# A change to a kernel

A Trainium2 kernel in Tile for eight cores. Each change is traced through the code before it is run; then its result is given, and at the end why.

## The inputs

From the reference program:

~~~python
kernel_name = 'mk_early_fusion_d1_tok_img512_r4_da41ed'
~~~

The reference program's inputs, by name, type and shape, before any split over the cores:

~~~text
x: bfloat16 [128, 3, 176, 208]
txt: bfloat16 [128, 32, 128]
L0_tok_W: bfloat16 [128, 768]
L0_tok_b: bfloat16 [128]
L0_tok_cls_token: bfloat16 [1, 1, 128]
L0_tok_pos_emb: bfloat16 [1, 144, 1]
L0_attn_We1: bfloat16 [128, 256]
L0_attn_be1: bfloat16 [256]
L0_attn_We2: bfloat16 [256, 128]
L0_attn_be2: bfloat16 [128]
L0_attn_Wk1: bfloat16 [128, 256]
L0_attn_bk1: bfloat16 [256]
L0_attn_Wk2: bfloat16 [256, 128]
L0_attn_bk2: bfloat16 [128]
L0_ffn_Wr: bfloat16 [128, 8]
L0_ffn_W1: bfloat16 [8, 128, 512]
L0_ffn_b1: bfloat16 [8, 512]
L0_ffn_W2: bfloat16 [8, 512, 128]
L0_ffn_b2: bfloat16 [8, 128]
~~~

## The kernel

This version passes the check below. Parts that the changes do not touch are left out, as marked.

~~~python
from concourse import mybir, bass
from concourse.libnrt import PhysicalAddress, logical_to_physical_core_id
from concourse.kernels.custom_comms.operand import remote_transfer, DstId, get_peer_info
BF = mybir.dt.bfloat16
F32 = mybir.dt.float32
FP = mybir.dt.float16
U32 = mybir.dt.uint32
ALU = mybir.AluOpType
ACTF = mybir.ActivationFunctionType
AX = mybir.AxisListType
GROUPS = [list(range(8))]
NB = 16
NP = 8
T = 176
H = 88
E = 8
J = 24
NT = 15
ROUNDS = 4
NEMB = 5
ORDER = [16, 12, 0, 8, 13, 9, 5, 1, 14, 10, 6, 2, 15, 7, 11, 3, 4]
SKEW = 4
CAP = 1024
def input_shard_spec():
    a = ("core_a", "core_b", "hbm")
    return {"x": (a, None, None, None), "txt": (a, None, None)}
def row_tiles(g):
    k, rho = divmod(g, 2)
    return (4 * k, 4 * k + 3) if rho == 0 else (4 * k + 1, 4 * k + 2)
def kernel(tc, ins, outs):
    nc = tc.nc
    x, txt, out = ins["x"], ins["txt"], outs[0]
    W, bias, cls, pos = (ins["L0_tok_" + n] for n in ("W", "b", "cls_token", "pos_emb"))
    We1, be1, We2, be2, Wk1, bk1, Wk2, bk2 = (
        ins["L0_attn_" + n] for n in ("We1", "be1", "We2", "be2", "Wk1", "bk1", "Wk2", "bk2"))
    Wr, W1, b1, W2, b2 = (ins["L0_ffn_" + n] for n in ("Wr", "W1", "b1", "W2", "b2"))
    PSUM = bass.MemoryType.PSUM
    pid = nc.partition_id()
    mm = nc.tensor.matmul
    import contextlib
    es = contextlib.ExitStack()
    with es:
        cp = es.enter_context(tc.tile_pool(name="const", bufs=1))
        ctile = lambda name, shape, dt: cp.tile(shape, dt, name=name)
        h2 = [ctile(f"h2_{k}", [H, 4, 128], F32) for k in range(NP)]
        xn2 = [ctile(f"xn2_{k}", [H, 4, 128], FP) for k in range(NP)]
# ... lines 47 to 53 left out
        identB = ctile("identB", [128, 128], BF)
# ... lines 55 to 60 left out
        pcol = ctile("pcol", [128, 2], F32)
        nc.gpsimd.iota(pcol[:], pattern=[[H, 2]], base=0, channel_multiplier=1, allow_small_or_imprecise_dtypes=True)
        m_e = ctile("m_e", [128, E], F32)
        nc.gpsimd.memset(m_e[:], 1.0)
        nc.gpsimd.affine_select(out=m_e[:], in_=m_e[:], pattern=[[-16, E]], compare_op=ALU.is_ge, fill=0.0, base=0, channel_multiplier=1)
        nc.gpsimd.affine_select(out=m_e[:], in_=m_e[:], pattern=[[16, E]], compare_op=ALU.is_ge, fill=0.0, base=15, channel_multiplier=-1)
        m_g = ctile("m_g", [128, 16], F32)
        nc.vector.tensor_reduce(out=m_g[:], in_=identF.rearrange("p (e g) -> p g e", e=E), axis=AX.X, op=ALU.add)
        m_eb = ctile("m_eb", [128, E], BF)
        nc.vector.tensor_copy(out=m_eb[:], in_=m_e[:])
        m_gb = ctile("m_gb", [128, 16], BF)
        nc.vector.tensor_copy(out=m_gb[:], in_=m_g[:])
        iot = ctile("iot", [96, T], F32)
        nc.gpsimd.iota(iot[:], pattern=[[1, T]], base=0, channel_multiplier=0, allow_small_or_imprecise_dtypes=True)
        iob = ctile("iob", [96, T], BF)
        nc.vector.tensor_copy(out=iob[:], in_=iot[:])
        fi = ctile("fi", [128, NT], F32)
        nc.gpsimd.iota(fi[:], pattern=[[1, NT]], base=1, channel_multiplier=0, allow_small_or_imprecise_dtypes=True)
        frac = ctile("frac", [128, ROUNDS, NT], F32)
        for r in range(ROUNDS):
            nc.vector.tensor_scalar(out=frac[:, r], in0=fi[:], scalar1=float(NT + 1) ** -(r + 1), scalar2=None, op0=ALU.mult)
        ones = ctile("ones", [128, 128], BF)
        nc.vector.memset(ones[:], 1.0)
        onesF = ctile("onesF", [128, 128], F32)
        nc.vector.memset(onesF[:], 1.0)
        aux = ctile("aux", [67, NP, 128], BF)
        nc.vector.memset(aux[64:67], 1.0)
# ... lines 88 to 94 left out
        nc.gpsimd.affine_select(out=sel[64:66, :, 0:144], in_=sel[64:66, :, 0:144], pattern=[[0, 2], [-1, 144]],
                                compare_op=ALU.is_ge, fill=0.0, base=1000, channel_multiplier=-1000)
        def wload(name, shape, dt, src, q):
            t = ctile(name, shape, dt)
            q.dma_start(out=t[:], in_=src)
            return t
        fp_ = es.enter_context(tc.tile_pool(name="ffn", bufs=1))
        ftile = lambda name, shape, dt: fp_.tile(shape, dt, name=name)
# ... lines 103 to 106 left out
        b2s = ctile("b2s", [128, E], F32)
        pmm = es.enter_context(tc.tile_pool(name="pmm", bufs=7, space=PSUM))
        plg = es.enter_context(tc.tile_pool(name="plg", bufs=1, space=PSUM))
        ab = contextlib.ExitStack()
        with ab:
            wp = ab.enter_context(tc.tile_pool(name="wp", bufs=2))
            w3 = ab.enter_context(tc.tile_pool(name="w3", bufs=3))
            w5 = ab.enter_context(tc.tile_pool(name="w5", bufs=4))
            xp = ab.enter_context(tc.tile_pool(name="xp", bufs=3))
            X = {}
            def load_x(k):
                t = xp.tile([96, 2, 2288], BF, name="X")
# ... lines 119 to 132 left out
            load_x(1)
            nc.gpsimd.dma_start(out=aux[0:64], in_=txt.rearrange("(k b) t d -> (b t) k d", b=2))
            nc.gpsimd.dma_start(out=aux[64:65], in_=bias[:].unsqueeze(0).unsqueeze(0).broadcast_to([1, NP, 128]))
            nc.gpsimd.dma_start(out=aux[65:66], in_=cls[0:1].broadcast_to([1, NP, 128]))
            nc.gpsimd.dma_start(out=sel[66:67, :, 0:144],
                                in_=pos[0:1, :, 0].unsqueeze(1).broadcast_to([1, 2, 144]))
            We1s = wload("We1s", [128, 256], BF, We1[:, :], nc.scalar)
            Wk1s = wload("Wk1s", [128, 256], BF, Wk1[:, :], nc.scalar)
            We2s = wload("We2s", [128, 2, 128], BF, We2.rearrange("(p c) d -> p c d", c=2), nc.scalar)
            Wk2s = wload("Wk2s", [128, 2, 128], BF, Wk2.rearrange("(p c) d -> p c d", c=2), nc.scalar)
            bvec = ctile("bvec", [128, 6], BF)
            nc.vector.memset(bvec[:], 0.0)
            nc.gpsimd.dma_start(out=bvec[:, 0:2], in_=be1[:].rearrange("(p c) -> p c", c=2))
            nc.gpsimd.dma_start(out=bvec[:, 2:4], in_=bk1[:].rearrange("(p c) -> p c", c=2))
            nc.gpsimd.dma_start(out=bvec[0:64, 4:6], in_=bk2[:].rearrange("(c p) -> p c", c=2))
            bv = ctile("bv", [128, 6], F32)
            nc.vector.tensor_copy(out=bv[:], in_=bvec[:])
            be2s = ctile("be2s", [128, 128], BF)
            nc.vector.memset(be2s[:], 0.0)
            nc.gpsimd.dma_start(out=be2s[0:1], in_=be2[:].unsqueeze(0))
            one0 = ctile("one0", [128, H], BF)
            nc.vector.memset(one0[:], 0.0)
            nc.vector.memset(one0[0:1], 1.0)
            WkP = ctile("WkP", [128, 2, 2, 128], BF)
            nc.vector.memset(WkP[:], 0.0)
            nc.vector.tensor_copy(out=WkP[:, :, :, 0:64], in_=Wk2s.rearrange("p c (q d) -> p c q d", q=2))
            Wrs = wload("Wrs", [128, E], BF, Wr[:, :], nc.gpsimd)
            WrG = ctile("WrG", [128, 16, 128], BF)
            nc.gpsimd.memset(WrG[:], 0.0)
            WrGf = WrG.rearrange("p g m -> p (g m)")
            for e in range(E):
                n = 15 * 129 + 1
                nc.gpsimd.tensor_copy(out=WrGf[:, e * 16:e * 16 + n:129],
                                      in_=Wrs[:, e:e + 1].broadcast_to([128, 16]))
            wps = pmm.tile([96, 8, 128], BF, name="mm")
            Wv = Wsb.rearrange("d (p1 s j c) -> d s j c p1", p1=16, s=2, j=8, c=3)
# ... lines 169 to 179 left out
            LG = {}
            def rstd_of(mv):
                ln = w5.tile([H, 4], F32, name="ln")
                nc.scalar.activation(out=ln[:], in_=mv[:, :, 1], func=ACTF.Ln, bias=epsc[0:H])
                rs = w5.tile([H, 4], F32, name="rs")
                nc.scalar.activation(out=rs[:], in_=ln[:], func=ACTF.Exp, scale=-0.5)
                nm = w5.tile([H, 4], F32, name="nm")
                nc.vector.scalar_tensor_tensor(out=nm[:], in0=mv[:, :, 0], scalar=-1.0, in1=rs[:], op0=ALU.mult, op1=ALU.mult)
                return rs, nm
            def pair(k):
# ... lines 190 to 192 left out
                hT = pmm.tile([128, 2, T], F32, name="mm")
# ... lines 194 to 197 left out
                hTs = wp.tile([128, 2, 2, H], F32, name="hTs")
                nc.scalar.activation(out=hTs.rearrange("p b j t -> p b t j"), in_=hT.rearrange("p b (t j) -> p b t j", j=2), func=ACTF.Copy)
                yield
                h = pmm.tile([H, 4, 128], F32, name="mm")
                for i in range(4):
                    nc.tensor.transpose(h[:, i], hTs[:, i // 2, i % 2], identF[:])
                hb = w5.tile([H, 4, 128], F32, name="hb")
                nc.scalar.activation(out=hb[:], in_=h[:], func=ACTF.Copy)
                yield
                st = w5.tile([H, 4, 6], F32, name="st")
                mv = w5.tile([H, 4, 2], F32, name="mv")
# ... lines 209 to 215 left out
                xn = wp.tile([H, 4, 128], FP, name="xn")
# ... lines 217 to 220 left out
                xTp = pmm.tile([128, 4, H], FP, name="mm")
                for i in range(4):
                    nc.tensor.transpose(xTp[:, i], xn[:, i], identH[0:H, 0:H])
                xT = wp.tile([128, 4, H], FP, name="xT")
# ... lines 225 to 227 left out
                def mlp1(nm_, w, col):
                    hs = w3.tile([128, 2, 4, H], FP, name="hid" + nm_)
                    hid[nm_] = hs
                    for c in range(2):
                        hp = pmm.tile([128, 4, H], F32, name="mm")
                        mm(hp[:], lhsT=w[:, c::2], rhs=xT[:], start=True, stop=True)
                        if nm_ == "k" and c == 0:
                            nc.vector.tensor_scalar(out=hs[:, c], in0=hp[:], scalar1=bv[:, col + c:col + c + 1], scalar2=0.0,
                                                    op0=ALU.add, op1=ALU.max)
                        else:
                            nc.scalar.activation(out=hs[:, c], in_=hp[:], func=ACTF.Relu, bias=bv[:, col + c:col + c + 1])
                mlp1("k", Wk1s, 2)
                yield
                mlp1("e", We1s, 0)
                kq = []
                for q in range(2):
                    kp = pmm.tile([128, 4, H], F32, name="mm")
                    for c in range(2):
                        mm(kp[:], lhsT=WkP[:, c, q], rhs=hid["k"][:, c], start=(c == 0), stop=(c == 1))
                    ks = w3.tile([128, 4, H], FP, name=f"kq{q}")
                    if q == 0:
                        nc.vector.tensor_scalar(out=ks[:], in0=kp[:], scalar1=bv[:, 4 + q:5 + q], scalar2=None, op0=ALU.add)
                    else:
                        nc.scalar.activation(out=ks[:], in_=kp[:], func=ACTF.Identity, bias=bv[:, 4 + q:5 + q])
                    kq.append(ks)
                Ks, Qs = kq
                yield
                ep = pmm.tile([H, 4, 128], F32, name="mm")
                mm(ep[:], lhsT=one0[:], rhs=be2s[:].unsqueeze(1).broadcast_to([128, 4, 128]), start=True, stop=False)
                for i in range(4):
                    for c in range(2):
                        mm(ep[:, i], lhsT=hid["e"][:, c, i], rhs=We2s[:, c], start=False, stop=(i == 3 and c == 1))
                em = embs_bufs[k % NEMB]
                nc.scalar.activation(out=em[:, :, 0:128], in_=ep[:], func=ACTF.Copy)
                scs = []
                for bb in range(2):
                    sc = pmm.tile([H, 2, T], F32, name="mm")
                    scs.append(sc)
                    for jq in range(2):
                        mm(sc[:, jq], lhsT=Qs[:, 2 * bb + jq], rhs=Ks[:, 2 * bb:2 * bb + 2], start=True, stop=True)
                dgs, mxs = [], []
                for bb in range(2):
                    mx = w5.tile([H, 2], F32, name=f"mx{bb}")
# ... lines 271 to 273 left out
                for bb in range(2):
                    mx = mxs[bb]
                    dg = wp.tile([H, 2, H], BF, name=f"dg{bb}")
# ... lines 277 to 282 left out
                for bb in range(2):
                    sT = pmm.tile([H, 2, T], F32, name="mm")
# ... lines 285 to 287 left out
                    AT = wp.tile([H, 2, T], FP, name=f"AT{bb}")
# ... lines 289 to 291 left out
                for bb in range(2):
                    AT = ATs[bb]
                    ot = pmm.tile([H, 2, 129], F32, name="mm")
                    for jq in range(2):
                        for jk in range(2):
                            mm(ot[:, jq], lhsT=AT[:, jk, jq * H:(jq + 1) * H], rhs=em[:, 2 * bb + jk], start=(jk == 0), stop=(jk == 1))
                    rc = w5.tile([H, 2], F32, name=f"rc{bb}")
                    nc.vector.reciprocal(out=rc[:], in_=ot[:, :, 128])
                    for jq in range(2):
                        nc.vector.scalar_tensor_tensor(out=h2[k][:, 2 * bb + jq], in0=ot[:, jq, 0:128], scalar=rc[:, jq:jq + 1],
                                                       in1=hb[:, 2 * bb + jq], op0=ALU.mult, op1=ALU.add)
                yield
                st = w5.tile([H, 4, 6], F32, name="st2")
                mv = w5.tile([H, 4, 2], F32, name="mv2")
                for i in range(4):
                    nc.vector.bn_stats(out=st[:, i], in_=h2[k][:, i])
                for i in range(4):
                    nc.vector.bn_aggr(out=mv[:, i], in_=st[:, i])
                yield
                rs, nm = rstd_of(mv)
                yield
                for i in range(4):
                    if i < 3:
# ... lines 315 to 320 left out
                x2p = pmm.tile([128, 4, H], FP, name="mm")
                for i in range(4):
                    nc.tensor.transpose(x2p[:, i], xn2[k][:, i], identH[0:H, 0:H])
                x2T = wp.tile([128, 4, H], FP, name="x2T")
                nc.scalar.activation(out=x2T[:], in_=x2p[:], func=ACTF.Copy)
                yield
                if k % 4 == 0:
                    LG[k // 4] = plg.tile([128, T], F32, name="LG")
                if k == 4:
                    mm(LG[1][:], lhsT=identF[:], rhs=cand[0]["L"][0][:], start=True, stop=False)
                for rho in range(2):
                    g = 2 * k + rho
                    rhs = x2T[:, 0:4:3] if rho == 0 else x2T[:, 1:3]
                    mm(LG[k // 4][:], lhsT=WrG[:, g], rhs=rhs, start=(g == 0), stop=(g % 8 == 7))
            def load_ffn():
                nc.sync.dma_start(out=W1s[:], in_=W1.rearrange("e d f -> d e f"))
                nc.sync.dma_start(out=W2s[:], in_=W2.rearrange("e (p c) d -> p e c d", c=4))
                nc.sync.dma_start(out=b1b[:], in_=b1.rearrange("e (p c) -> p e c", c=4))
                nc.sync.dma_start(out=b2b[:], in_=b2[:, :])
            cand = [{}, {}]
            def cand_load(half):
                cd = cand[half]
                cd["L"] = [ftile(f"L{half}{r}", [128, T], F32) for r in range(3)]
                cd["V"] = ftile(f"V{half}", [128, J + 1], F32)
                cd["I"] = ftile(f"I{half}", [128, J], U32)
                nc.vector.tensor_copy(out=cd["L"][0][:], in_=LG[half][:])
            def cand_round(half, r):
                cd = cand[half]
                vs, cur = cd["V"][:, 8 * r:8 * r + 8], cd["L"][r]
                nc.vector.max(out=vs, in_=cur[:])
                if r + 1 < J // 8:
                    nc.vector.match_replace(out=cd["L"][r + 1][:], in_to_replace=vs, in_values=cur[:], imm_value=-3.0e38)
            def cand_index(half, r):
                cd = cand[half]
                nc.vector.max_index(out=cd["I"][:, 8 * r:8 * r + 8], in_max=cd["V"][:, 8 * r:8 * r + 8], in_values=cd["L"][r][:])
            def cand_send(half):
                cd = cand[half]
                idxb = cd["idx"] = ftile(f"idxb{half}", [128, J], BF)
                nc.vector.tensor_copy(out=idxb[:], in_=cd["I"][:])
                scratch = nc.dram_tensor(f"idx_scratch{half}", [128, J], BF)
                nc.sync.dma_start(out=scratch[:, :], in_=idxb[:])
                rep_ = cd["rep"] = ftile("idxrep", [H, E, 8 * J], BF)
                nc.sync.dma_start(out=rep_[:], in_=scratch.rearrange("(e g) j -> e (g j)", e=E)[:, half * 8 * J:(half + 1) * 8 * J]
                                  .unsqueeze(0).broadcast_to([H, E, 8 * J]))
                cd["P"] = [ftile(f"P{sx}", [H, E, 8, J], BF) for sx in range(2)]
                cd["XE"] = ftile(f"XE{half}", [128, E, 8, J], FP)
            def cand_onehot(half, sx):
                cd = cand[half]
                nc.vector.tensor_scalar(out=cd["P"][sx].rearrange("p e g j -> p (e g j)"), in0=cd["rep"].rearrange("p e n -> p (e n)"),
                                        scalar1=pcol[0:H, sx:sx + 1], scalar2=None, op0=ALU.is_equal)
            def cand_gather(half, g2):
                cd = cand[half]
                gp = pmm.tile([128, 2, E, J], F32, name="mm")
                for gg in range(2):
                    g = half * 8 + 2 * g2 + gg
                    for sx, i in enumerate(row_tiles(g)):
                        mm(gp[:, gg], lhsT=xn2[i // 4][:, i % 4], rhs=cd["P"][sx][:, :, 2 * g2 + gg], start=(sx == 0), stop=(sx == 1))
                o = cd["XE"][:, :, 2 * g2:2 * g2 + 2].rearrange("p e g j -> p g e j")
                if g2 % 2:
                    nc.scalar.activation(out=o, in_=gp[:], func=ACTF.Copy)
                else:
                    nc.vector.tensor_copy(out=o, in_=gp[:])
            icol = ftile("icol", [96, 2, 16], BF)
            Q = [ftile(f"Q{h_}", [96, 2, 8, T], BF) for h_ in range(2)]
            def index_columns(half):
                icp = pmm.tile([96, 2, 8], F32, name="mm")
                am = ftile(f"am{half}", [128, E, J], BF)
                nc.vector.tensor_tensor(out=am[:], in0=cand[half]["idx"][:].unsqueeze(1).broadcast_to([128, E, J]),
                                        in1=m_eb[:].unsqueeze(2).broadcast_to([128, E, J]), op=ALU.mult)
                for q in range(2):
                    mm(icp[:, q], lhsT=am[:, 4 * q:4 * q + 4].rearrange("p e j -> p (e j)"),
                       rhs=m_gb[:, 8 * half:8 * half + 8], start=True, stop=True)
                nc.vector.tensor_copy(out=icol[:, :, 8 * half:8 * half + 8], in_=icp[:])
            def scatter_onehot(half, q):
                nc.vector.tensor_tensor(out=Q[half][:, q], in0=iob[:].unsqueeze(1).broadcast_to([96, 8, T]),
                                        in1=icol[:, q, 8 * half:8 * half + 8].unsqueeze(2).broadcast_to([96, 8, T]), op=ALU.is_equal)
            def candidates_a():
                cand_load(0)
                for r in range(3):
                    cand_round(0, r)
                    cand_index(0, r)
                    if r < 2:
                        yield
                cand_send(0)
                yield
                index_columns(0)
                yield
                yield
                scatter_onehot(0, 0)
                yield
                yield
                scatter_onehot(0, 1)
                yield
                yield
                for sx in range(2):
                    cand_onehot(0, sx)
                    yield
                for g2 in range(4):
                    cand_gather(0, g2)
                    yield
            live = []
            tick, started = 0, 0
            EN = mybir.EngineType
            with tc.manual_schedule(engines={EN.PE, EN.Activation, EN.DVE, EN.Pool}):
                while live or started < NP:
                    if started < NP and tick % SKEW == 0:
                        live.append([pair(started), 0])
                        started += 1
                        if started == 6:
# ... lines 430 to 437 left out
        sp = es.enter_context(tc.tile_pool(name="sp", bufs=2))
        of = out.rearrange("(r b) (t two) d -> t r b (two d)", two=2, r=8)
        rp = es.enter_context(tc.tile_pool(name="rp", bufs=1))
        V = cand[1]["V"] = None
# ... lines 442 to 444 left out
        YT = [ftile(f"YT{h_}", [128, 8, E, J], BF) for h_ in range(2)]
        S = [ftile(f"S{c}", [H, 4, 256], BF) for c in range(4)]
        RV = ftile("RV", [128, J + 1], F32)
        RB = ftile("RB", [128, 3], F32)
        RET = ftile("RET", [128, 3], F32)
        hid_ = {}
        def ffn_in(half, e):
            Hs = hid_[half, e] = sp.tile([128, 4, 8 * J], BF, name="Hs")
            for c2 in range(2):
                hp = pmm.tile([128, 2, 8 * J], F32, name="mm")
                for cc_ in range(2):
                    mm(hp[:, cc_], lhsT=W1s[:, e, 2 * c2 + cc_::4], rhs=cand[half]["XE"][:, e].rearrange("p g j -> p (g j)"), start=True, stop=True)
                for cc_ in range(2):
                    c = 2 * c2 + cc_
                    nc.scalar.activation(out=Hs[:, c], in_=hp[:, cc_], func=ACTF.Gelu, bias=b1s[:, 4 * e + c:4 * e + c + 1])
        yps = {}
        def ffn_out(half, e):
            if e % 2 == 0:
                yps[half] = pmm.tile([128, 2, 8, J], F32, name="mm")
            yp = yps[half]
            for c in range(4):
                mm(yp[:, e % 2].rearrange("p g j -> p (g j)"), lhsT=W2s[:, e, c], rhs=hid_[half, e][:, c], start=(c == 0), stop=(c == 3))
            if e % 2:
                nc.vector.tensor_tensor(out=YT[half][:, :, e - 1:e + 1].rearrange("p g e j -> p e g j"), in0=yp[:],
                                        in1=b2s[:, e - 1:e + 1].unsqueeze(2).unsqueeze(3).broadcast_to([128, 2, 8, J]), op=ALU.add)
        Y = [ftile(f"Y{h_}", [96, 2, 8, 128], BF) for h_ in range(2)]
        wcol = ftile("wcol", [96, 2, 16], F32)
        def weigh(half, g4):
            tp = pmm.tile([96, 4, 2, 128], BF, name="mm")
            for gg in range(4):
                for q in range(2):
                    nc.tensor.transpose(tp[:, gg, q], YT[half][:, 4 * g4 + gg, 4 * q:4 * q + 4].rearrange("p e j -> p (e j)"), identB[:])
            g0 = 8 * half + 4 * g4
            nc.vector.tensor_tensor(out=Y[half][:, :, 4 * g4:4 * g4 + 4].rearrange("p q g d -> p g q d"), in0=tp[:],
                                    in1=wcol[:, :, g0:g0 + 4].rearrange("p q g -> p g q").unsqueeze(3).broadcast_to([96, 4, 2, 128]),
                                    op=ALU.mult)
        def scatter(k):
            half, c, kk = k // 4, k // 2, k % 2
            sc = pmm.tile([H, 4, 128], F32, name="mm")
            on_act = k in (5, 7)
            if on_act:
                mm(sc[:], lhsT=identF[0:H, 0:H], rhs=h2[k][:], start=True, stop=False)
            for rho in range(2):
                g = 2 * k + rho
                for sx, i in enumerate(row_tiles(g)):
                    for q in range(2):
                        mm(sc[:, i % 4], lhsT=Q[half][:, q, g % 8, sx * H:(sx + 1) * H], rhs=Y[half][:, q, g % 8], start=(q == 0 and not on_act), stop=(q == 1 and (not on_act or (rho == 1 and sx == 1))))
            o = S[c][:, 2 * kk:2 * kk + 2].rearrange("p b (j d) -> p (b j) d", j=2)
            if on_act:
                nc.scalar.activation(out=o, in_=sc[:], func=ACTF.Copy)
            else:
                nc.vector.tensor_tensor(out=o, in0=sc[:], in1=h2[k][:], op=ALU.add)
        def bracket():
            mmx = ftile("mmx", [128, 3], F32)
            nc.vector.tensor_copy(out=mmx[:, 0:2], in_=RV[:, 0:8:7])
            nc.vector.tensor_scalar(out=mmx[:, 2:3], in0=RV[:, 7:8], scalar1=-1.0, scalar2=None, op0=ALU.mult)
            mdg = ftile("mdg", [128, 3, 128], F32)
            nc.vector.tensor_tensor(out=mdg[:], in0=identF[:].unsqueeze(1).broadcast_to([128, 3, 128]),
                                    in1=mmx[:].unsqueeze(2).broadcast_to([128, 3, 128]), op=ALU.mult)
            mrow = plg.tile([128, 3, 128], F32, name="LG")
# ... lines 505 to 507 left out
            lo = ftile("lo", [128, 1], F32)
# ... lines 509 to 511 left out
            fst = ftile("fst", [128, ROUNDS, NT], F32)
# ... lines 513 to 515 left out
            em_ = ftile("em_", [128, 1], F32)
            nc.gpsimd.tensor_tensor(out=em_[:], in0=eul[:, 0:1], in1=xm[:], op=ALU.pow)
            return lo, fst, em_
        def search(r, lo, fst):
            cmp_ = sp.tile([128, NT, J], BF, name="cmp")
            nc.vector.scalar_tensor_tensor(out=cmp_[:], in0=RV[:, 0:J].unsqueeze(1).broadcast_to([128, NT, J]), scalar=lo[:],
                                           in1=fst[:, r].unsqueeze(2).broadcast_to([128, NT, J]), op0=ALU.subtract, op1=ALU.is_ge)
            cn = sp.tile([128, NT], BF, name="cn")
            with nc.allow_low_precision(reason="counts up to 24 are exact"):
                nc.vector.tensor_reduce(out=cn[:], in_=cmp_[:], axis=AX.X, op=ALU.add)
            cs = plg.tile([128, NT], F32, name="LG")
            mm(cs[:], lhsT=ones[:], rhs=cn[:], start=True, stop=True)
            return cs
        def narrow(r, cs, lo, fst):
            ge = sp.tile([128, NT], F32, name="ge")
            cnt = sp.tile([128, 1], F32, name="cnt")
            nc.vector.tensor_scalar(out=ge[:], in0=cs[:], scalar1=float(CAP) - 0.5, scalar2=0.0, op0=ALU.is_ge, op1=ALU.add,
                                    accum_out=cnt[:])
            nlo = sp.tile([128, 1], F32, name="nlo")
            nc.vector.scalar_tensor_tensor(out=nlo[:], in0=cnt[:], scalar=fst[:, r, 0:1], in1=lo[:], op0=ALU.mult, op1=ALU.add)
            return nlo
        with tc.manual_schedule(engines={EN.PE, EN.Activation, EN.DVE}):
            cand_load(1)
            V = cand[1]["V"]
# ... lines 540 to 544 left out
            bt = plg.tile([128, E], BF, name="LG")
# ... lines 546 to 561 left out
            ffn_in(0, 1)
            lo, fst, em_ = bracket()
            ffn_out(0, 0)
            ffn_in(0, 2)
            cs = search(0, lo, fst)
            ffn_out(0, 1)
            ffn_in(0, 3)
            lo = narrow(0, cs, lo, fst)
            se = ftile("se", [128, 1], F32)
            nc.vector.tensor_tensor(out=se[:], in0=em_[:], in1=RV[:, J:J + 1], op=ALU.mult)
            zs = plg.tile([128, 1], F32, name="LG")
            mm(zs[:], lhsT=onesF[:], rhs=se[:], start=True, stop=True)
            rz = ftile("rz", [128, 1], F32)
            ffn_out(0, 2)
            ffn_in(0, 4)
            cs = search(1, lo, fst)
            cand_onehot(1, 0)
            nc.vector.reciprocal(out=rz[:], in_=zs[:])
            ffn_out(0, 3)
            ffn_in(0, 5)
            lo = narrow(1, cs, lo, fst)
            nc.vector.tensor_tensor(out=RET[:, 0:1], in0=em_[:], in1=rz[:], op=ALU.mult)
            ffn_out(0, 4)
            ffn_in(0, 6)
            cs = search(2, lo, fst)
            cand_onehot(1, 1)
            ffn_out(0, 5)
            ffn_in(0, 7)
            lo = narrow(2, cs, lo, fst)
            for g2 in range(4):
                cand_gather(1, g2)
            ffn_out(0, 6)
            cs = search(3, lo, fst)
            ffn_out(0, 7)
            ffn_in(1, 0)
            lo = narrow(3, cs, lo, fst)
            nc.vector.tensor_copy(out=RET[:, 1:2], in_=lo[:])
            nc.vector.tensor_tensor(out=RET[:, 2:3], in0=RV[:, J - 1:J], in1=lo[:], op=ALU.is_ge)
            with tc.collective(replica_groups=GROUPS, shared_outs=[RB[:]], sems=1) as cc:
                inc = cc.remote_dma_broadcast_einops(RB[:], RET[:], remote_sem=cc.sems[0],
                                                     rearrange="R (S b) t -> S (R b) t", sizes={"b": 16})
                cc.wait_inc(cc.sems[0], inc, acquire=[RB[:]])
            Wl = ftile("Wl", [128, J], F32)
            nc.gpsimd.tensor_tensor(out=Wl[:], in0=eul[:], in1=xw[:], op=ALU.pow)
            index_columns(1)
            ffn_in(1, 1)
            ffn_out(1, 0)
            wsl = ftile("wsl", [128, J], F32)
            nc.vector.tensor_scalar(out=wsl[:], in0=V[:, 0:J], scalar1=RB[:, 1:2], scalar2=RB[:, 0:1], op0=ALU.is_ge, op1=ALU.mult)
            wv = ftile("wv", [128, J], F32)
            nc.vector.tensor_tensor(out=wv[:], in0=wsl[:], in1=Wl[:], op=ALU.mult)
            amw = ftile("amw", [128, E, J], F32)
            nc.vector.tensor_tensor(out=amw[:], in0=wv[:].unsqueeze(1).broadcast_to([128, E, J]),
                                    in1=m_e[:].unsqueeze(2).broadcast_to([128, E, J]), op=ALU.mult)
            wcp = plg.tile([96, 2, 16], F32, name="LG")
            for q in range(2):
                mm(wcp[:, q], lhsT=amw[:, 4 * q:4 * q + 4].rearrange("p e j -> p (e j)"), rhs=m_g[:], start=True, stop=True)
            nc.vector.tensor_copy(out=wcol[:], in_=wcp[:])
            weigh(0, 0)
            ffn_in(1, 2)
            ffn_out(1, 1)
            scatter(0)
            weigh(0, 1)
            scatter(1)
            ffn_in(1, 3)
            ffn_out(1, 2)
            scatter(2)
            scatter(3)
            ffn_in(1, 4)
            ffn_out(1, 3)
            ffn_in(1, 5)
            ffn_out(1, 4)
            scatter_onehot(1, 0)
            ffn_in(1, 6)
            ffn_out(1, 5)
            scatter_onehot(1, 1)
            ffn_in(1, 7)
            ffn_out(1, 6)
            ffn_out(1, 7)
            weigh(1, 0)
            weigh(1, 1)
            for k in range(4, 8):
                scatter(k)
        for c in range(4):
            R = rp.tile([H, 7, 4, 256], BF, name=f"R{c}")
            with tc.collective(replica_groups=GROUPS, shared_outs=[R[:]], sems=1, alternate_barrier_sems=True) as cc:
                for arm in tc.SwitchCoreId([EN.Pool, EN.SP], n=512):
                    me = arm.logical % 8
                    base = arm.logical - me
                    at = lambda r: PhysicalAddress.from_phys(logical_to_physical_core_id(base + r, arm.node_id_4), node_id=arm.node_id_4)
                    dst = at(0)
# ... lines 653 to 663 left out
~~~

## The check

Each version is built for the chip and then run in the instruction-level simulator with its race detector on. The run must end, and the outputs must be finite and agree with the reference within bounds. A version can fail by a data race, a semaphore race, a deadlock, NaN or inf, wrong values, a read of memory that it has not written, or a refusal by the build. The simulator fills memory that was never written with NaN and refuses most reads of bytes that still belong to an earlier tile. Tile gives a tile its slot at its first write; tiles of one tag take their slots in the order in which the code first writes them, while other ready work may be reordered; a deadlock over slots is found when the kernel is built. The race detector takes semaphore waits and drains, with what follows from them, as order. Queue order serves between TensorE's matmuls and transposes, except in the row-tile case below; on another engine it does not order a compute instruction's write after an earlier compute instruction's read, whatever the distance. It also counts as data races, when nothing orders them, two engines on one PSUM bank and 32-partition quadrant, reads included; two matmuls from different row tiles of one tiling mode into one bank and quadrant; and two Pool instructions in which different Q7 cores both read or both write the same 16 partitions, the cores being counted from each operand's start partition. A wait on an engine's compute instruction covers its earlier compute instructions. Most reads of SBUF or PSUM bytes last written under another tensor's name are refused, padding included.

## Change 1, to the kernel above

~~~diff
--- before.py
+++ after.py
@@ -17,6 +17,7 @@
 J = 24
 NT = 15
 ROUNDS = 4
+NKQ = 3
 NEMB = 5
 ORDER = [16, 12, 0, 8, 13, 9, 5, 1, 14, 10, 6, 2, 15, 7, 11, 3, 4]
 SKEW = 4
@@ -66,14 +67,6 @@
         nc.gpsimd.affine_select(out=m_e[:], in_=m_e[:], pattern=[[16, E]], compare_op=ALU.is_ge, fill=0.0, base=15, channel_multiplier=-1)
         m_g = ctile("m_g", [128, 16], F32)
         nc.vector.tensor_reduce(out=m_g[:], in_=identF.rearrange("p (e g) -> p g e", e=E), axis=AX.X, op=ALU.add)
-        m_eb = ctile("m_eb", [128, E], BF)
-        nc.vector.tensor_copy(out=m_eb[:], in_=m_e[:])
-        m_gb = ctile("m_gb", [128, 16], BF)
-        nc.vector.tensor_copy(out=m_gb[:], in_=m_g[:])
-        iot = ctile("iot", [96, T], F32)
-        nc.gpsimd.iota(iot[:], pattern=[[1, T]], base=0, channel_multiplier=0, allow_small_or_imprecise_dtypes=True)
-        iob = ctile("iob", [96, T], BF)
-        nc.vector.tensor_copy(out=iob[:], in_=iot[:])
         fi = ctile("fi", [128, NT], F32)
         nc.gpsimd.iota(fi[:], pattern=[[1, NT]], base=1, channel_multiplier=0, allow_small_or_imprecise_dtypes=True)
         frac = ctile("frac", [128, ROUNDS, NT], F32)
@@ -140,22 +133,25 @@
             Wk1s = wload("Wk1s", [128, 256], BF, Wk1[:, :], nc.scalar)
             We2s = wload("We2s", [128, 2, 128], BF, We2.rearrange("(p c) d -> p c d", c=2), nc.scalar)
             Wk2s = wload("Wk2s", [128, 2, 128], BF, Wk2.rearrange("(p c) d -> p c d", c=2), nc.scalar)
-            bvec = ctile("bvec", [128, 6], BF)
+            bvec = ctile("bvec", [128, 5], BF)
             nc.vector.memset(bvec[:], 0.0)
             nc.gpsimd.dma_start(out=bvec[:, 0:2], in_=be1[:].rearrange("(p c) -> p c", c=2))
             nc.gpsimd.dma_start(out=bvec[:, 2:4], in_=bk1[:].rearrange("(p c) -> p c", c=2))
-            nc.gpsimd.dma_start(out=bvec[0:64, 4:6], in_=bk2[:].rearrange("(c p) -> p c", c=2))
-            bv = ctile("bv", [128, 6], F32)
+            nc.gpsimd.dma_start(out=bvec[:, 4:5], in_=bk2[:].unsqueeze(1))
+            bv = ctile("bv", [128, 5], F32)
             nc.vector.tensor_copy(out=bv[:], in_=bvec[:])
-            be2s = ctile("be2s", [128, 128], BF)
-            nc.vector.memset(be2s[:], 0.0)
-            nc.gpsimd.dma_start(out=be2s[0:1], in_=be2[:].unsqueeze(0))
-            one0 = ctile("one0", [128, H], BF)
-            nc.vector.memset(one0[:], 0.0)
-            nc.vector.memset(one0[0:1], 1.0)
-            WkP = ctile("WkP", [128, 2, 2, 128], BF)
-            nc.vector.memset(WkP[:], 0.0)
-            nc.vector.tensor_copy(out=WkP[:, :, :, 0:64], in_=Wk2s.rearrange("p c (q d) -> p c q d", q=2))
+            be2b = ctile("be2b", [H, 128], BF)
+            nc.gpsimd.dma_start(out=be2b[:], in_=be2[:].unsqueeze(0).broadcast_to([H, 128]))
+            be2s = ctile("be2s", [H, 128], F32)
+            nc.vector.tensor_copy(out=be2s[:], in_=be2b[:])
+            KQ = []
+            for i in range(NKQ):
+                pr = []
+                for q in range(2):
+                    t = ctile(f"kq{i}{q}", [128, 4, H], FP)
+                    nc.gpsimd.memset(t[64:128], 0.0)
+                    pr.append(t)
+                KQ.append(pr)
             Wrs = wload("Wrs", [128, E], BF, Wr[:, :], nc.gpsimd)
             WrG = ctile("WrG", [128, 16, 128], BF)
             nc.gpsimd.memset(WrG[:], 0.0)
@@ -237,26 +233,21 @@
                         else:
                             nc.scalar.activation(out=hs[:, c], in_=hp[:], func=ACTF.Relu, bias=bv[:, col + c:col + c + 1])
                 mlp1("k", Wk1s, 2)
+                hb2 = w3.tile([H, 4, 128], F32, name="hb2")
+                nc.gpsimd.tensor_tensor(out=hb2[:], in0=hb[:], in1=be2s[:].unsqueeze(1).broadcast_to([H, 4, 128]), op=ALU.add)
                 yield
                 mlp1("e", We1s, 0)
-                kq = []
-                for q in range(2):
-                    kp = pmm.tile([128, 4, H], F32, name="mm")
+                kp = pmm.tile([128, 4, H], F32, name="mm")
+                for c in range(2):
+                    mm(kp[:], lhsT=Wk2s[:, c], rhs=hid["k"][:, c], start=(c == 0), stop=(c == 1))
+                Ks, Qs = KQ[k % NKQ]
+                nc.vector.tensor_scalar(out=Ks[0:64], in0=kp[0:64], scalar1=bv[0:64, 4:5], scalar2=None, op0=ALU.add)
+                nc.scalar.activation(out=Qs[0:64], in_=kp[64:128], func=ACTF.Identity, bias=bv[64:128, 4:5])
+                yield
+                ep = pmm.tile([H, 4, 128], F32, name="mm")
+                for i in range(4):
                     for c in range(2):
-                        mm(kp[:], lhsT=WkP[:, c, q], rhs=hid["k"][:, c], start=(c == 0), stop=(c == 1))
-                    ks = w3.tile([128, 4, H], FP, name=f"kq{q}")
-                    if q == 0:
-                        nc.vector.tensor_scalar(out=ks[:], in0=kp[:], scalar1=bv[:, 4 + q:5 + q], scalar2=None, op0=ALU.add)
-                    else:
-                        nc.scalar.activation(out=ks[:], in_=kp[:], func=ACTF.Identity, bias=bv[:, 4 + q:5 + q])
-                    kq.append(ks)
-                Ks, Qs = kq
-                yield
-                ep = pmm.tile([H, 4, 128], F32, name="mm")
-                mm(ep[:], lhsT=one0[:], rhs=be2s[:].unsqueeze(1).broadcast_to([128, 4, 128]), start=True, stop=False)
-                for i in range(4):
-                    for c in range(2):
-                        mm(ep[:, i], lhsT=hid["e"][:, c, i], rhs=We2s[:, c], start=False, stop=(i == 3 and c == 1))
+                        mm(ep[:, i], lhsT=hid["e"][:, c, i], rhs=We2s[:, c], start=(c == 0), stop=(c == 1))
                 em = embs_bufs[k % NEMB]
                 nc.scalar.activation(out=em[:, :, 0:128], in_=ep[:], func=ACTF.Copy)
                 scs = []
@@ -299,7 +290,7 @@
                     nc.vector.reciprocal(out=rc[:], in_=ot[:, :, 128])
                     for jq in range(2):
                         nc.vector.scalar_tensor_tensor(out=h2[k][:, 2 * bb + jq], in0=ot[:, jq, 0:128], scalar=rc[:, jq:jq + 1],
-                                                       in1=hb[:, 2 * bb + jq], op0=ALU.mult, op1=ALU.add)
+                                                       in1=hb2[:, 2 * bb + jq], op0=ALU.mult, op1=ALU.add)
                 yield
                 st = w5.tile([H, 4, 6], F32, name="st2")
                 mv = w5.tile([H, 4, 2], F32, name="mv2")
@@ -357,16 +348,16 @@
                 cd = cand[half]
                 idxb = cd["idx"] = ftile(f"idxb{half}", [128, J], BF)
                 nc.vector.tensor_copy(out=idxb[:], in_=cd["I"][:])
-                scratch = nc.dram_tensor(f"idx_scratch{half}", [128, J], BF)
-                nc.sync.dma_start(out=scratch[:, :], in_=idxb[:])
-                rep_ = cd["rep"] = ftile("idxrep", [H, E, 8 * J], BF)
-                nc.sync.dma_start(out=rep_[:], in_=scratch.rearrange("(e g) j -> e (g j)", e=E)[:, half * 8 * J:(half + 1) * 8 * J]
-                                  .unsqueeze(0).broadcast_to([H, E, 8 * J]))
-                cd["P"] = [ftile(f"P{sx}", [H, E, 8, J], BF) for sx in range(2)]
+                scratch = nc.dram_tensor(f"idx_scratch{half}", [16, E, J], BF)
+                nc.sync.dma_start(out=scratch.rearrange("g e j -> e g j"), in_=idxb[:])
+                rep_ = cd["rep"] = ftile("idxrep", [H, 8, E * J], BF)
+                nc.sync.dma_start(out=rep_.rearrange("p g n -> p (g n)"), in_=scratch[8 * half:8 * half + 8].rearrange("g e j -> (g e j)")
+                                  .unsqueeze(0).broadcast_to([H, 8 * E * J]))
+                cd["P"] = [ftile(f"P{sx}", [H, 8, E, J], BF) for sx in range(2)]
                 cd["XE"] = ftile(f"XE{half}", [128, E, 8, J], FP)
             def cand_onehot(half, sx):
                 cd = cand[half]
-                nc.vector.tensor_scalar(out=cd["P"][sx].rearrange("p e g j -> p (e g j)"), in0=cd["rep"].rearrange("p e n -> p (e n)"),
+                nc.vector.tensor_scalar(out=cd["P"][sx].rearrange("p g e j -> p (g e j)"), in0=cd["rep"].rearrange("p g n -> p (g n)"),
                                         scalar1=pcol[0:H, sx:sx + 1], scalar2=None, op0=ALU.is_equal)
             def cand_gather(half, g2):
                 cd = cand[half]
@@ -374,26 +365,25 @@
                 for gg in range(2):
                     g = half * 8 + 2 * g2 + gg
                     for sx, i in enumerate(row_tiles(g)):
-                        mm(gp[:, gg], lhsT=xn2[i // 4][:, i % 4], rhs=cd["P"][sx][:, :, 2 * g2 + gg], start=(sx == 0), stop=(sx == 1))
+                        mm(gp[:, gg], lhsT=xn2[i // 4][:, i % 4], rhs=cd["P"][sx][:, 2 * g2 + gg], start=(sx == 0), stop=(sx == 1))
                 o = cd["XE"][:, :, 2 * g2:2 * g2 + 2].rearrange("p e g j -> p g e j")
                 if g2 % 2:
                     nc.scalar.activation(out=o, in_=gp[:], func=ACTF.Copy)
                 else:
                     nc.vector.tensor_copy(out=o, in_=gp[:])
-            icol = ftile("icol", [96, 2, 16], BF)
-            Q = [ftile(f"Q{h_}", [96, 2, 8, T], BF) for h_ in range(2)]
-            def index_columns(half):
-                icp = pmm.tile([96, 2, 8], F32, name="mm")
-                am = ftile(f"am{half}", [128, E, J], BF)
-                nc.vector.tensor_tensor(out=am[:], in0=cand[half]["idx"][:].unsqueeze(1).broadcast_to([128, E, J]),
-                                        in1=m_eb[:].unsqueeze(2).broadcast_to([128, E, J]), op=ALU.mult)
-                for q in range(2):
-                    mm(icp[:, q], lhsT=am[:, 4 * q:4 * q + 4].rearrange("p e j -> p (e j)"),
-                       rhs=m_gb[:, 8 * half:8 * half + 8], start=True, stop=True)
-                nc.vector.tensor_copy(out=icol[:, :, 8 * half:8 * half + 8], in_=icp[:])
-            def scatter_onehot(half, q):
-                nc.vector.tensor_tensor(out=Q[half][:, q], in0=iob[:].unsqueeze(1).broadcast_to([96, 8, T]),
-                                        in1=icol[:, q, 8 * half:8 * half + 8].unsqueeze(2).broadcast_to([96, 8, T]), op=ALU.is_equal)
+            Q = [ftile(f"Q{h_}", [96, 2, 8, 2, H], BF) for h_ in range(2)]
+            def scatter_onehot(half, g2, eng):
+                qp = pmm.tile([96, 2, 2, 2, H], BF, name="mm")
+                for gg in range(2):
+                    for q in range(2):
+                        for sx in range(2):
+                            nc.tensor.transpose(qp[:, q, gg, sx], cand[half]["P"][sx][:, 2 * g2 + gg, 4 * q:4 * q + 4].rearrange("p e j -> p (e j)"),
+                                                identB[0:H, 0:H])
+                o = Q[half][:, :, 2 * g2:2 * g2 + 2]
+                if eng == "act":
+                    nc.scalar.activation(out=o, in_=qp[:], func=ACTF.Copy)
+                else:
+                    nc.vector.tensor_copy(out=o, in_=qp[:])
             def candidates_a():
                 cand_load(0)
                 for r in range(3):
@@ -402,21 +392,14 @@
                     if r < 2:
                         yield
                 cand_send(0)
-                yield
-                index_columns(0)
-                yield
-                yield
-                scatter_onehot(0, 0)
-                yield
-                yield
-                scatter_onehot(0, 1)
-                yield
-                yield
+                for _ in range(6):
+                    yield
                 for sx in range(2):
                     cand_onehot(0, sx)
                     yield
                 for g2 in range(4):
                     cand_gather(0, g2)
+                    scatter_onehot(0, g2, "act")
                     yield
             live = []
             tick, started = 0, 0
@@ -460,13 +443,13 @@
         yps = {}
         def ffn_out(half, e):
             if e % 2 == 0:
-                yps[half] = pmm.tile([128, 2, 8, J], F32, name="mm")
-            yp = yps[half]
+                yps[half, e // 2] = pmm.tile([128, 2, 8, J], F32, name="mm")
+            yp = yps[half, e // 2]
             for c in range(4):
                 mm(yp[:, e % 2].rearrange("p g j -> p (g j)"), lhsT=W2s[:, e, c], rhs=hid_[half, e][:, c], start=(c == 0), stop=(c == 3))
-            if e % 2:
-                nc.vector.tensor_tensor(out=YT[half][:, :, e - 1:e + 1].rearrange("p g e j -> p e g j"), in0=yp[:],
-                                        in1=b2s[:, e - 1:e + 1].unsqueeze(2).unsqueeze(3).broadcast_to([128, 2, 8, J]), op=ALU.add)
+        def ffn_evac(half, e2):
+            nc.vector.tensor_tensor(out=YT[half][:, :, 2 * e2:2 * e2 + 2].rearrange("p g e j -> p e g j"), in0=yps[half, e2][:],
+                                    in1=b2s[:, 2 * e2:2 * e2 + 2].unsqueeze(2).unsqueeze(3).broadcast_to([128, 2, 8, J]), op=ALU.add)
         Y = [ftile(f"Y{h_}", [96, 2, 8, 128], BF) for h_ in range(2)]
         wcol = ftile("wcol", [96, 2, 16], F32)
         def weigh(half, g4):
@@ -488,7 +471,7 @@
                 g = 2 * k + rho
                 for sx, i in enumerate(row_tiles(g)):
                     for q in range(2):
-                        mm(sc[:, i % 4], lhsT=Q[half][:, q, g % 8, sx * H:(sx + 1) * H], rhs=Y[half][:, q, g % 8], start=(q == 0 and not on_act), stop=(q == 1 and (not on_act or (rho == 1 and sx == 1))))
+                        mm(sc[:, i % 4], lhsT=Q[half][:, q, g % 8, sx], rhs=Y[half][:, q, g % 8], start=(q == 0 and not on_act), stop=(q == 1 and (not on_act or (rho == 1 and sx == 1))))
             o = S[c][:, 2 * kk:2 * kk + 2].rearrange("p b (j d) -> p (b j) d", j=2)
             if on_act:
                 nc.scalar.activation(out=o, in_=sc[:], func=ACTF.Copy)
@@ -569,31 +552,25 @@
             lo = narrow(0, cs, lo, fst)
             se = ftile("se", [128, 1], F32)
             nc.vector.tensor_tensor(out=se[:], in0=em_[:], in1=RV[:, J:J + 1], op=ALU.mult)
-            zs = plg.tile([128, 1], F32, name="LG")
-            mm(zs[:], lhsT=onesF[:], rhs=se[:], start=True, stop=True)
-            rz = ftile("rz", [128, 1], F32)
+            cs = search(1, lo, fst)
+            ffn_evac(0, 0)
             ffn_out(0, 2)
             ffn_in(0, 4)
-            cs = search(1, lo, fst)
+            zs = pmm.tile([128, 1], F32, name="mm")
+            mm(zs[:], lhsT=onesF[:], rhs=se[:], start=True, stop=True)
+            lo = narrow(1, cs, lo, fst)
+            cs = search(2, lo, fst)
+            rz = ftile("rz", [128, 1], F32)
+            nc.vector.reciprocal(out=rz[:], in_=zs[:])
+            nc.vector.tensor_tensor(out=RET[:, 0:1], in0=em_[:], in1=rz[:], op=ALU.mult)
             cand_onehot(1, 0)
-            nc.vector.reciprocal(out=rz[:], in_=zs[:])
             ffn_out(0, 3)
             ffn_in(0, 5)
-            lo = narrow(1, cs, lo, fst)
-            nc.vector.tensor_tensor(out=RET[:, 0:1], in0=em_[:], in1=rz[:], op=ALU.mult)
             ffn_out(0, 4)
             ffn_in(0, 6)
-            cs = search(2, lo, fst)
+            lo = narrow(2, cs, lo, fst)
+            cs = search(3, lo, fst)
             cand_onehot(1, 1)
-            ffn_out(0, 5)
-            ffn_in(0, 7)
-            lo = narrow(2, cs, lo, fst)
-            for g2 in range(4):
-                cand_gather(1, g2)
-            ffn_out(0, 6)
-            cs = search(3, lo, fst)
-            ffn_out(0, 7)
-            ffn_in(1, 0)
             lo = narrow(3, cs, lo, fst)
             nc.vector.tensor_copy(out=RET[:, 1:2], in_=lo[:])
             nc.vector.tensor_tensor(out=RET[:, 2:3], in0=RV[:, J - 1:J], in1=lo[:], op=ALU.is_ge)
@@ -601,11 +578,14 @@
                 inc = cc.remote_dma_broadcast_einops(RB[:], RET[:], remote_sem=cc.sems[0],
                                                      rearrange="R (S b) t -> S (R b) t", sizes={"b": 16})
                 cc.wait_inc(cc.sems[0], inc, acquire=[RB[:]])
+            ffn_evac(0, 1)
+            for g2 in range(4):
+                cand_gather(1, g2)
+            ffn_out(0, 5)
+            ffn_in(0, 7)
+            ffn_evac(0, 2)
             Wl = ftile("Wl", [128, J], F32)
             nc.gpsimd.tensor_tensor(out=Wl[:], in0=eul[:], in1=xw[:], op=ALU.pow)
-            index_columns(1)
-            ffn_in(1, 1)
-            ffn_out(1, 0)
             wsl = ftile("wsl", [128, J], F32)
             nc.vector.tensor_scalar(out=wsl[:], in0=V[:, 0:J], scalar1=RB[:, 1:2], scalar2=RB[:, 0:1], op0=ALU.is_ge, op1=ALU.mult)
             wv = ftile("wv", [128, J], F32)
@@ -613,31 +593,43 @@
             amw = ftile("amw", [128, E, J], F32)
             nc.vector.tensor_tensor(out=amw[:], in0=wv[:].unsqueeze(1).broadcast_to([128, E, J]),
                                     in1=m_e[:].unsqueeze(2).broadcast_to([128, E, J]), op=ALU.mult)
+            ffn_out(0, 6)
+            ffn_in(1, 0)
             wcp = plg.tile([96, 2, 16], F32, name="LG")
             for q in range(2):
                 mm(wcp[:, q], lhsT=amw[:, 4 * q:4 * q + 4].rearrange("p e j -> p (e j)"), rhs=m_g[:], start=True, stop=True)
             nc.vector.tensor_copy(out=wcol[:], in_=wcp[:])
+            ffn_out(0, 7)
+            ffn_in(1, 1)
+            ffn_evac(0, 3)
             weigh(0, 0)
+            ffn_out(1, 0)
             ffn_in(1, 2)
+            scatter(0)
+            scatter(1)
+            weigh(0, 1)
             ffn_out(1, 1)
-            scatter(0)
-            weigh(0, 1)
-            scatter(1)
             ffn_in(1, 3)
-            ffn_out(1, 2)
             scatter(2)
             scatter(3)
+            ffn_evac(1, 0)
+            scatter_onehot(1, 0, "dve")
+            ffn_out(1, 2)
             ffn_in(1, 4)
+            scatter_onehot(1, 1, "dve")
             ffn_out(1, 3)
             ffn_in(1, 5)
+            ffn_evac(1, 1)
+            scatter_onehot(1, 2, "dve")
             ffn_out(1, 4)
-            scatter_onehot(1, 0)
             ffn_in(1, 6)
+            scatter_onehot(1, 3, "dve")
             ffn_out(1, 5)
-            scatter_onehot(1, 1)
             ffn_in(1, 7)
+            ffn_evac(1, 2)
             ffn_out(1, 6)
             ffn_out(1, 7)
+            ffn_evac(1, 3)
             weigh(1, 0)
             weigh(1, 1)
             for k in range(4, 8):
~~~

### Trace

1. The hunks, in order.
- `NKQ = 3`: number of K/Q buffer pairs.
- Removes `m_eb`, `m_gb`, `iot`, `iob`.
- `bvec`/`bv` shrink to 5 columns, `bk2` on 128 partitions. `be2b`/`be2s` become `[H,128]`. `one0` and `WkP` go. Six const tiles `kq{i}{q}` arrive, with a Pool memset of `[64:128]`.
- `pair`: new `hb2` (w3, Pool add). One `kp` tile is read by DVE at `[0:64]` and ACT at `[64:128]`. `ep` groups start at `c == 0`.
- The residual reads `hb2`.
- `cand_send`, `cand_onehot`, `cand_gather`: layouts become `g e j`.
- `scatter_onehot`: bf16 PE transposes of `P` into `qp` (tag `mm`), `Q` becomes `[96,2,8,2,H]`.
- `candidates_a`: yields and calls.
- `yps` keyed by `(half, e // 2)`, evacuation split into `ffn_evac`.
- `scatter` indexes `Q[..., sx]`.
- Tail schedule reordered; `zs` moves from `plg` to `pmm`.

2. Removed names. The only printed readers of `m_eb`, `m_gb`, `iob`, `icol` were `index_columns` and the old `scatter_onehot`, both gone; both calls of `index_columns` are removed. `m_e` and `m_g` stay for `amw` and `wcp`.

3. K and Q values. Old: `WkP[:, c, q, 0:64]` is `Wk2s[:, c, 64q:64q+64]`, bias `bk2[64q+p]`. New: `kp` partition d is output feature d, so K is 0..63 and Q is 64..127, and `bv[d,4] = bk2[d]` matches both slices. Are partitions 64..127 of `Ks`, `Qs` defined for the 128-row score matmul? `nc.gpsimd.memset(t[64:128], 0.0)` writes them under that name, and zeros add nothing. Pairs 0, 3, 6 share `KQ[0]`; the rewrite of `Ks[0:64]` follows the earlier score reads through Tile's dependency tracking on that tile.

4. Two engines on `kp`. `[128,4,88]` fp32 is 1408 bytes, one bank. DVE reads quadrants 0 and 1, ACT reads 2 and 3. The Trainium skill's "PSUM — Partial Sum Buffer" states that different quadrants of one bank run clean, so no collision. The ACT instruction reads from partition 64, with its bias also at 64, and writes from partition 0; on the legality of that shift the Trainium skill does not say, and it stays an open risk of refusal.

5. `ep`. Order: i=0 c=0 start, c=1 add; i=1 c=0 start clears the bank's bits. Group 0 is complete by then, and a start clears bits, not data. The same holds through i=3. All 512 columns are written before the copy to `em`.

6. Moving `be2`. Old: `h2 = (sum A·(emb+be2))·rc + hb`. With `rc` the reciprocal of column 128, the weights sum to one provided that column of `em` holds ones (lines left out; the change does not touch them). Then the bias passes through unchanged and `hb2 = hb + be2` is equal. The Pool add uses SBUF operands only, all from partition 0, so cores line up. `hb2` has three slots; its life runs from the `mlp1("k")` stage to the residual, across yields partly left out, against one pair every `SKEW = 4` ticks. It is shorter than the life of `hb` was with four slots; the exact overlap cannot be counted.

7. Index layout. Partition `e*16+g` of `idxb` goes to `scratch[g,e,:]`; all 16×8×24 elements are written. The reload takes g from `8*half`, 8×192 = 1536 elements per partition, the same as before. `P[sx][:, 2*g2+gg]` is `[H,E,J]`, 192 columns, matching `gp[:, gg]`.

8. New `Q`. `P[sx][p,g,e,j] = (idx == p + 88*sx)`. The transpose of `[88, 96]` gives `[96 (e j), 88]`, equal to the old `Q[:, q, g, sx*H:(sx+1)*H]`. `qp` is 8×88×2 = 1408 bytes; each output starts at a multiple of 176 bytes with even length 88, so pairs fill aligned words. `Q` keeps 2×8×176 elements. `P{sx}` has one slot per tag: half 0's readers, gather and now the transposes, end inside `candidates_a`, before `cand_onehot(1, 0)`.

9. Slots of `plg` (one). New order: `cs0`, read by `narrow(0)`; `cs1`, `narrow(1)`; `cs2`, `narrow(2)`; `cs3`, `narrow(3)`; `wcp`. Each read is issued before the next write. Closed.

10. `ffn_out(0, 1)` still runs before `narrow(0)`; `ffn_evac(0, 0)` follows it. Evacs (0,1), (0,2), (0,3) follow `ffn_out` 3, 5, 7, and likewise for half 1. `weigh(0,0)` follows `ffn_evac(0,3)`; `ffn_in(1,0)` follows the four gathers. `Hs` has two slots: `ffn_in(e+1)` always follows `ffn_out(e-1)`, for instance `ffn_in(0,7)` after `ffn_out(0,5)` and `ffn_in(1,0)` after `ffn_out(0,6)`.

11. Slots of `mm` (seven) while `yps` tiles are held. Question: can a PE write wait for a slot whose release sits behind it? Before the collective the allocations run: `yps[0,1]`, hp4a, hp4b, `zs`, hp5a, hp5b, `yps[0,2]`, hp6a, hp6b. Held long: `yps[0,1]` and `yps[0,2]`. The hp tiles are freed by ACT Gelu and `zs` by the reciprocal, which reads the `zs` matmul and stands on VectorE behind `narrow(1)` and the compare and reduce of `search(2)`; none of these needs a matmul issued after that of `zs`. If slots come from a free pool, five remain and nothing blocks.

12. The stricter case, strict rotation with distance seven. The seventh allocation after `yps[0,1]` is hp6a in `ffn_in(0, 6)`; it would need `ffn_evac(0, 1)`, issued on DVE after `narrow(3)`. `narrow(3)` needs the `cs3` matmul, which PE issues after hp6a. That would be a cycle. Which rule applies? The scheduler takes a slot from the free pool at the first write or waits for one, so hp6a takes a slot freed by hp4a; the passing `ffn_out` also held `yp`, but only across about three allocations, so it gives no test of rotation. The cycle exists only under rotation, which the printed lines do not impose.

13. The collective now sits between `ffn_out(0, 4)` and `ffn_out(0, 5)`: `yps[0,2]` holds one finished group (`e % 2 == 0`, stop at c=3), and the second group starts later in disjoint columns. `yps[0,1]` is fully written and read afterwards. `[128,2,8,24]` fp32 is 1536 bytes, one bank each. After it: gp×4, hp7×2 with `yps[0,2]` held, leaving six slots.

14. SBUF. Added per partition: six `kq` tiles 6×704 = 4224, `hb2` 3×2048 = 6144, `be2b`/`be2s` 768. Removed: w3 `kq0`,`kq1` 2×3×704 = 4224, `WkP` 1024, `iot`/`iob` 1056, `am` 768, `one0`, old `be2s` 432. Net growth is about 3.6 KiB; the total cannot be formed.

15. Pool neighbours. The memsets of `t[64:128]` write 64..127 with cores counted from the start partition. `be2s` is read by every `hb2` add from partition 0, always by the same cores.

16. Weighing. No fault is certain. Possible, in order met: a refusal of the partition-shifted activation or of space at build; a slot deadlock on `mm` or `hb2` at build. The riskiest new access is the pair of reads of `kp`, closed by the slices `kp[0:64]` and `kp[64:128]`, with the padding closed by `memset(t[64:128], 0.0)`. The forecast is a pass.

Verdict before the run: it passes the check (chance of passing: 66 in 100).

### Result

The version passed the check.

## Why change 1 passed

A near version deadlocked:

~~~text
concourse.bass_interp.DeadlockException: Deadlock detected!
Tile LG_1852 (needed by I-1853, InstMatmult from kernel.py::510) is waiting for a slot of tag 'LG' (without tag= or offset=, a tile's tag is its name) of pool 'plg' (bufs=1); all of that tag's slots are held by LG_1818.
If the tiles on a line above must be live at the same time, raise bufs= for their tag or give some of them another tag.
Core 0, ins I-1855, InstMatmult from kernel.py::449 deadlocked waiting for instruction I-1853, InstMatmult from kernel.py::510 to start in instruction I-1855
[cut]
~~~

From that version to this one:

~~~diff
--- before.py
+++ after.py
@@ -553,12 +553,15 @@
             se = ftile("se", [128, 1], F32)
             nc.vector.tensor_tensor(out=se[:], in0=em_[:], in1=RV[:, J:J + 1], op=ALU.mult)
-            zs = plg.tile([128, 1], F32, name="LG")
             cs = search(1, lo, fst)
             ffn_evac(0, 0)
             ffn_out(0, 2)
             ffn_in(0, 4)
+            zs = pmm.tile([128, 1], F32, name="mm")
             mm(zs[:], lhsT=onesF[:], rhs=se[:], start=True, stop=True)
             lo = narrow(1, cs, lo, fst)
             cs = search(2, lo, fst)
+            rz = ftile("rz", [128, 1], F32)
+            nc.vector.reciprocal(out=rz[:], in_=zs[:])
+            nc.vector.tensor_tensor(out=RET[:, 0:1], in0=em_[:], in1=rz[:], op=ALU.mult)
             cand_onehot(1, 0)
             ffn_out(0, 3)
@@ -569,7 +572,4 @@
             cs = search(3, lo, fst)
             cand_onehot(1, 1)
-            rz = ftile("rz", [128, 1], F32)
-            nc.vector.reciprocal(out=rz[:], in_=zs[:])
-            nc.vector.tensor_tensor(out=RET[:, 0:1], in0=em_[:], in1=rz[:], op=ALU.mult)
             lo = narrow(3, cs, lo, fst)
             nc.vector.tensor_copy(out=RET[:, 1:2], in_=lo[:])
~~~

The tightest place is the tag `LG` of `plg`, which has `bufs=1`. The deciding rule comes from the message: a tile waits for a slot of its tag while another tile holds it. A tile takes the slot at its first write and keeps it until its last access, here a read, is done.

In the near version `zs = plg.tile([128, 1], F32, name="LG")` was written before `search(2, lo, fst)`, while `nc.vector.reciprocal(out=rz[:], in_=zs[:])` stood after `search(3, lo, fst)`. The reciprocal queued on VectorE behind `narrow(2, cs, lo, fst)`, which needs the `cs` matmul, which needs the slot `zs` holds. By the line offsets of the diffs, line 510 is `mm(cs[:], lhsT=ones[:], rhs=cn[:], ...)` in `search` and line 449 is the matmul in `ffn_out`. The first `cs` written after `zs` is that of `search(2)`, so `LG_1852` is that tile, `LG_1818` is `zs`, and I-1855 is an `ffn_out` matmul stuck behind I-1853 on TensorE. The `zs` write is also issued before `narrow(1)` reads its `cs`, but that wait ends, since `narrow(1)` needs only work issued before the `zs` matmul.

This version has `zs = pmm.tile([128, 1], F32, name="mm")`, so from `search(0, lo, fst)` on `LG` holds only tiles whose reader is issued before the next write: each `cs` before its `narrow`, then `wcp`. The early reciprocal frees the `mm` slot soon. The original kernel had `zs` in `plg` safely: `narrow(0)` preceded its write, and the reciprocal was queued on VectorE before `narrow(1)`, the first instruction there to need the `cs` matmul that waits for the slot of `zs`. Either move alone: not run. The pass settles nothing about the chip.

The trace in hindsight. Step 9 decided it: with `zs` gone from `plg`, every `LG` tile is read before the next is written. It did not test `zs` left in `plg`.

Step 6 is right that the life of `hb2` is shorter than that of `hb` was, but this does not prove that three slots suffice: the overlap depends on left-out yields. Step 12 rested on the builder's free-pool allocation; its count (hp6a seventh after `yps[0,1]`) is right. Step 6's ones in column 128 of `em` rested on left-out lines. The byte counts recompute: 1408, 1536, and net 3632 over the tiles that step 14 lists. Step 14 left out `m_eb`, `m_gb` and `icol` (112 bytes) and the dropped column of `bvec` and `bv` (6 bytes), so the net before padding is 3514 bytes, about 3.4 KiB and not 3.6.

The result settles, for the check, the partition-shifted activation, SBUF space, and the slots of `mm` and `hb2`.

To carry over. When a change reorders a `manual_schedule` block, list each tile of a `bufs=1` tag in write order and check that its last reader does not queue behind an instruction that needs the next tile of that tag.
